# A change to a kernel

A Trainium2 kernel in Tile for eight cores. Each change is traced through the code before it is run; then its result is given, and at the end why.

## The inputs

From the reference program:

~~~python
kernel_name = 'mk_sandwich_d1_jaxref_r4_3a0c24'
~~~

The reference program's inputs, by name, type and shape, before any split over the cores:

~~~text
L0_attn_x: bfloat16 [16, 1024, 256]
L0_attn_Wq: bfloat16 [256, 256]
L0_attn_Wk: bfloat16 [256, 256]
L0_attn_Wv: bfloat16 [256, 256]
L0_attn_Wo: bfloat16 [256, 256]
L0_attn_lambda_q1: bfloat16 [8]
L0_attn_lambda_k1: bfloat16 [8]
L0_attn_lambda_q2: bfloat16 [8]
L0_attn_lambda_k2: bfloat16 [8]
L0_attn_subln_g: bfloat16 [16]
L0_ffn_gate_w: bfloat16 [32, 256]
L0_ffn_gate_b: bfloat16 [32]
L0_ffn_w1: bfloat16 [32, 257, 1024]
L0_ffn_w2: bfloat16 [32, 1025, 256]
~~~

## The kernel

This version passes the check below.

~~~python
import math
import ml_dtypes
import numpy as np
import concourse.bass as bass
import concourse.tile as tile
from concourse import mybir
from concourse.kernels.custom_comms.mesh import tile_mesh_einops_device
BF = mybir.dt.bfloat16
F32 = mybir.dt.float32
F16 = mybir.dt.float16
I16 = mybir.dt.int16
ACT = mybir.ActivationFunctionType
ALU = mybir.AluOpType
AX = mybir.AxisListType
GROUPS = [list(range(8))]
S = 1024
NT = 8
D = 256
LAMBDA_INIT = 0.8 - 0.6 * math.exp(-0.3 * 12)
EPS = 1e-5
SC = 128.0 * math.log2(math.e)
EXP_BIAS = float(round(127 * 128 - 128 * math.log2(1.5 * 1.0009)))
DVE_STEPS = (1, 6, 9, 14)
FREQ = np.array([1.0, 10.0, 100.0, float.fromhex("0x1.f40002p+9")], np.float32)
SAFE = 60.0
def input_shard_spec():
    ax = ("core_a", "core_b", "hbm")
    return {
        "L0_attn_x": (ax, None, None),
        "L0_ffn_w1": (ax, None, None),
        "L0_ffn_w2": (ax, None, None),
    }
def rope_tables():
    p = np.arange(128)
    col = np.arange(S)
    tok = (col % 128) * 8 + col // 128
    ang = (tok.astype(np.float32)[None, :] * FREQ[(p % 8) // 2][:, None]).astype(np.float32)
    ang = ang.astype(np.float64)
    return np.cos(ang).astype(np.float16), np.sin(ang).astype(np.float16)
def kernel(tc: tile.TileContext, ins: dict, outs: list) -> None:
    from contextlib import ExitStack
    with ExitStack() as ctx:
        _kernel(ctx, tc, ins, outs)
def _kernel(ctx, tc, ins, outs):
    nc = tc.nc
    V, A, G, PE = nc.vector, nc.scalar, nc.gpsimd, nc.tensor
    x_in = ins["L0_attn_x"]
    w1_in, w2_in = ins["L0_ffn_w1"], ins["L0_ffn_w2"]
    out = outs[0]
    const = ctx.enter_context(tc.sbuf_pool(name="const", bufs=1))
    pb = ctx.enter_context(tc.sbuf_pool(name="pb", bufs=2))
    pp = ctx.enter_context(tc.sbuf_pool(name="pp", bufs=11))
    wk = ctx.enter_context(tc.sbuf_pool(name="wk", bufs=2))
    ps_sc = ctx.enter_context(tc.psum_pool(name="ps_sc", bufs=3))
    ps_acc = ctx.enter_context(tc.psum_pool(name="ps_acc", bufs=1))
    ps_m = ctx.enter_context(tc.psum_pool(name="ps_m", bufs=1))
    def inline(arr, name):
        return nc.inline_tensor(np.ascontiguousarray(arr), name=name)
    xs = [pb.tile([128, NT, D], BF, name="xt") for _ in range(2)]
    xv = [x_in[b, :, :].rearrange("(p t) d -> p t d", p=128) for b in range(2)]
    for h in range(4):
        nc.sync.dma_start(out=xs[0][:, 2 * h : 2 * h + 2], in_=xv[0][:, 2 * h : 2 * h + 2])
    wq = {}
    ident = const.tile([128, 128], BF, name="ident")
    for nm in ("Wk", "Wq", "Wv", "Wo"):
        w = const.tile([128, 2, D], BF, name="w_" + nm)
        nc.scalar.dma_start(out=w[:], in_=ins["L0_attn_" + nm][:, :].rearrange("(k p) n -> p k n", p=128))
        wq[nm] = w
        if nm == "Wk":
            nc.scalar.dma_start(out=ident[:], in_=inline(np.eye(128).astype(ml_dtypes.bfloat16), "c_ident")[:, :])
    cos_np, sin_np = rope_tables()
    cosT = const.tile([128, S], F16, name="cosT")
    sinT = const.tile([128, S], F16, name="sinT")
    nc.sync.dma_start(out=cosT[:], in_=inline(cos_np, "c_cos")[:, :])
    nc.sync.dma_start(out=sinT[:], in_=inline(sin_np, "c_sin")[:, :])
    p_ = np.arange(128)
    misc_np = np.zeros((128, 8), np.float32)
    for j in range(4):
        misc_np[:, j] = np.where((p_ % 32) // 8 == j, SC / math.sqrt(8.0), 0.0)
    cmisc = const.tile([128, 8], F32, name="cmisc")
    nc.sync.dma_start(out=cmisc[:], in_=inline(misc_np, "c_misc")[:, :])
    oneh_np = np.zeros((4, 4, 32), np.float32)
    for a in range(4):
        oneh_np[a, a, :] = 1.0
    oneh = const.tile([4, 4, 32], BF, name="oneh")
    nc.sync.dma_start(out=oneh[:], in_=inline(oneh_np.astype(ml_dtypes.bfloat16), "c_oneh")[:, :, :])
    blk = const.tile([128, 16], BF, name="blk")
    blk_np = (p_[:, None] // 8 == np.arange(16)[None, :]).astype(ml_dtypes.bfloat16)
    nc.sync.dma_start(out=blk[:], in_=inline(blk_np, "c_blk")[:, :])
    mhalf = const.tile([128, 16], F32, name="mhalf")
    V.memset(mhalf[:], -0.5)
    lamv = const.tile([128, 4, 8], BF, name="lamv")
    for i, nm in enumerate(("lambda_q1", "lambda_k1", "lambda_q2", "lambda_k2")):
        nc.sync.dma_start(out=lamv[:, i, :], in_=ins["L0_attn_" + nm][:].partition_broadcast(128))
    gsub = const.tile([128, 1], BF, name="gsub")
    for r in range(8):
        nc.gpsimd.dma_start(out=gsub[16 * r : 16 * r + 16, :], in_=ins["L0_attn_subln_g"][:].unsqueeze(1))
    gw = const.tile([32, D], BF, name="gw")
    nc.sync.dma_start(out=gw[:], in_=ins["L0_ffn_gate_w"][:, :])
    gb = const.tile([32, 1], BF, name="gb")
    nc.sync.dma_start(out=gb[:], in_=ins["L0_ffn_gate_b"][:].unsqueeze(1))
    gbf = const.tile([32, 1], F32, name="gbf")
    V.tensor_copy(gbf[:], gb[:])
    w1s = const.tile([128, 4, 2, 1024], BF, name="w1s")
    w2s = const.tile([128, 4, 8, D], BF, name="w2s")
    b1s = const.tile([4, 1024], BF, name="b1s")
    b2s = const.tile([4, D], BF, name="b2s")
    def load_ffn(after):
        for a in range(4):
            V.tensor_copy(w1s[0:1, a, 0, 0:1], after)
            V.tensor_copy(w2s[0:1, a, 0, 0:1], after)
            nc.sync.dma_start(out=w1s[:, a], in_=w1_in[a, 0:256, :].rearrange("(k p) h -> p k h", p=128))
            nc.sync.dma_start(out=w2s[:, a], in_=w2_in[a, 0:1024, :].rearrange("(k p) h -> p k h", p=128))
        nc.sync.dma_start(out=b1s[:], in_=w1_in[:, 256, :])
        nc.sync.dma_start(out=b2s[:], in_=w2_in[:, 1024, :])
    wr = {}
    for nm in ("Wq", "Wk"):
        w = const.tile([128, 2, D], BF, name="wr_" + nm)
        V.tensor_scalar_mul(w[:, :, 0::2], wq[nm][:, :, 1::2], -1.0)
        V.tensor_copy(w[:, :, 1::2], wq[nm][:, :, 0::2])
        wr[nm] = w
    st_ = {"wide": True, "now": 0}
    def mt(shape, dtype, name):
        if st_["wide"]:
            return ps_sc.tile(shape, dtype, name=name, tag="sc")
        return ps_m.tile(shape, dtype, name=name, tag="m")
    late = {}
    def setup_late():
        gs = const.tile([128, 1], F32, name="gs")
        V.tensor_scalar_mul(gs[:], gsub[:], 1.0 - LAMBDA_INIT)
        wo = const.tile([128, 2, D], BF, name="wo")
        V.tensor_scalar_mul(wo[:], wq["Wo"][:], gs[:])
        lp = const.tile([128, 2, 8], F32, name="lp")
        V.tensor_tensor(lp[:], lamv[:, 0::2, :], lamv[:, 1::2, :], ALU.mult)
        ls = const.tile([128, 2], F32, name="ls")
        V.tensor_reduce(ls[:], lp[:], AX.X, ALU.add)
        le = const.tile([128, 2], F32, name="le")
        A.activation(le[:], ls[:], ACT.Exp)
        nlam = const.tile([128, 1], F32, name="nlam")
        V.tensor_tensor(nlam[:], le[:, 1:2], le[:, 0:1], ALU.subtract)
        V.tensor_scalar_add(nlam[:], nlam[:], -LAMBDA_INIT)
        gwT = const.tile([128, 2, 32], BF, name="gwT")
        gp = mt([128, 2, 32], BF, "gp")
        for k in range(2):
            PE.transpose(gp[:, k, :], gw[:, 128 * k : 128 * k + 128], ident[:32, :32])
        V.tensor_copy(gwT[:], gp[:])
        late.update(wo=wo, nlam=nlam, gwT=gwT)
    def rstd_of(mv, n):
        ve = wk.tile([128, NT], F32, name="ve", bufs=4)
        G.tensor_scalar(ve[:, :n], mv[:, :, 1], EPS, None, ALU.add)
        rs = wk.tile([128, NT], F32, name="rs", bufs=4)
        G.tensor_tensor(rs[:, :n], ve[:, :n], mhalf[:, :n], ALU.pow)
        return rs
    def ln_stats(src, n):
        mv = wk.tile([128, NT, 2], F32, name="mv", bufs=4)
        for t in range(n):
            st = wk.tile([128, 6], F32, name="st", bufs=4)
            V.bn_stats(st[:], src(t))
            V.bn_aggr(mv[:, t, :], st[:])
        return mv[:, :n, :], rstd_of(mv[:, :n, :], n)
    class Batch:
        pass
    HOLD, EVAC, WAIT = -1, -2, -3
    def par(*gens):
        live = [[g, 0] for g in gens]
        while live:
            if st_["wide"]:
                live.append(live.pop(0))
            it = next((it for it in live if it[1] <= st_["now"]), None)
            if it:
                try:
                    n = next(it[0]) or 1
                    while n < 0 and not st_["wide"]:
                        yield n
                        n = next(it[0]) or 1
                    it[1] = st_["now"] + max(n, 1) - 1
                except StopIteration:
                    live.remove(it)
                    continue
            yield
    def prep_ln(B, b):
        xt = xs[b]
        B.xn = pb.tile([128, NT, D], BF, name="xn", tag="xn", bufs=1)
        for h in range(4):
            mv, rs = ln_stats(lambda t: xt[:, 2 * h + t, :], 2)
            yield 2
            for t in range(2):
                eng = G if t and st_["wide"] else V
                eng.tensor_scalar(
                    B.xn[:, 2 * h + t, :], xt[:, 2 * h + t, :], mv[:, t, 0:1], rs[:, t : t + 1], ALU.subtract, ALU.mult
                )
            yield
    def load_x1():
        V.tensor_copy(xs[1][0:1, 0, 0:1], Bs[0].kT[0:1, 0, 0:1])
        nc.sync.dma_start(out=xs[1][:], in_=xv[1])
        yield 4
    def prep_xT(B):
        B.xT = pb.tile([128, 2, S], BF, name="xT", bufs=1)
        for t2 in range(4):
            tp = mt([128, 2, 2, 128], BF, "tp")
            for k in range(2):
                for t in range(2):
                    PE.transpose(tp[:, k, t, :], B.xn[:, 2 * t2 + t, 128 * k : 128 * k + 128], ident[:])
            yield EVAC
            V.tensor_copy(B.xT[:, :, 256 * t2 : 256 * t2 + 256], tp[:].rearrange("p k t c -> p k (t c)"))
            yield
    def prep_qk(B, c):
        if c == 0:
            B.kT = pb.tile([128, 2, S], BF, name="kT")
            B.qm = []
            B.big = pb.tile([128, 2, 2, 4], F32, name="big")
            G.memset(B.big[:], 0.0)
        wide = st_["wide"]
        qc = pb.tile([128, 4, S], BF, name="qm", bufs=4)
        B.qm.append(qc)
        n = 512 if wide else 256
        order = [(nm, h) for nm in ("Wk", "Wq") for h in range(S // n)]
        if wide:
            order = [("Wk", 0), ("Wq", 0), ("Wk", 1), ("Wq", 1)]
        add = V if wide else G
        for nm, h in order:
            sl = slice(n * h, n * h + n)
            ts = []
            pa = mt([128, 2, n], F32, "pa")
            for z, w in ((0, wq[nm]), (1, wr[nm])):
                for k in range(2):
                    PE.matmul(pa[:, z, :], w[:, k, 128 * c : 128 * c + 128], B.xT[:, k, sl], start=(k == 0), stop=(k == 1))
                if z == 0:
                    yield HOLD
            yield EVAC
            for z, tab in ((0, cosT), (1, sinT)):
                t1 = wk.tile([128, n], F32, name="t1", bufs=3)
                V.tensor_tensor(t1[:], pa[:, z, :], tab[:, sl], ALU.mult)
                ts.append(t1)
            if nm == "Wk":
                add.tensor_tensor(B.kT[:, c, sl], ts[0][:], ts[1][:], ALU.add)
            else:
                qT = wk.tile([128, n], BF, name="qT", bufs=2)
                yield
                V.tensor_tensor(qT[:], ts[0][:], ts[1][:], ALU.add)
                V.tensor_reduce(B.big[:, c, 1, h : h + 1], qT[:], AX.X, ALU.max, apply_absolute_value=True)
                for j in range(4):
                    V.tensor_scalar_mul(qc[:, j, sl], qT[:], cmisc[:, j : j + 1])
            yield
    def guard(B):
        for c in range(2):
            V.tensor_reduce(B.big[:, c, 0, 0:1], B.kT[:, c, :], AX.X, ALU.max, apply_absolute_value=True)
            yield
        red = wk.tile([128, 2, 2], F32, name="red", bufs=1)
        V.tensor_reduce(red[:], B.big[:], AX.X, ALU.max)
        pr = wk.tile([128, 2, 128], BF, name="pr", bufs=1)
        for c in range(2):
            V.tensor_tensor(
                pr[:, c, :],
                red[:, c, 0:1].broadcast_to([128, 128]),
                red[:, c, 1:2].broadcast_to([128, 128]),
                ALU.mult,
            )
        yield 2
        pg = mt([128, 2, 16], F32, "pg")
        for c in range(2):
            PE.matmul(pg[:, c, :], pr[:, c, :], blk[:], start=True, stop=True)
        yield EVAC
        mx = wk.tile([128, 1], F32, name="mx", bufs=1)
        V.tensor_reduce(mx[:], pg[:].rearrange("p c g -> p (c g)"), AX.X, ALU.max)
        V.tensor_scalar(mx[:], mx[:], SAFE * math.sqrt(8.0), None, ALU.is_le)
        B.unsafe = pb.tile([128, 1], mybir.dt.int32, name="unsafe")
        V.tensor_scalar(B.unsafe[:], mx[:], 0.5, None, ALU.is_lt)
        yield
    def fallback():
        for B, tag in zip(Bs, ("xn", "xT")):
            B.slow = pb.tile([128, NT, D], BF, name="slow" + tag, tag=tag, bufs=1)
            G.memset(B.slow[:], 0.0)
        either = wk.tile([1, 1], mybir.dt.int32, name="either", bufs=1)
        V.tensor_tensor(either[:], Bs[0].unsafe[0:1, :], Bs[1].unsafe[0:1, :], ALU.max)
        yield 4
        reg = nc.values_load(either[0:1, 0:1], min_val=0, max_val=1)
        yield 2
        with tc.If(reg > 0):
            for B in Bs:
                attention_with_max(B)
        yield
    def attention_with_max(B):
        with tc.For_i(0, 2, 1) as jj:
            with tc.For_i(0, NT, 1) as t:
                for c in range(2):
                    qd = wk.tile([128, 2, 128], BF, name="qd", bufs=1)
                    for jl in range(2):
                        V.tensor_copy(qd[:, jl : jl + 1, :], B.qm[c][:, bass.ds(2 * jj + jl, 1), bass.ds(128 * t, 128)])
                    for i in range(4):
                        vd = wk.tile([128, NT, 17], BF, name="vd", bufs=1)
                        V.tensor_copy(vd[:], B.va[:, :, bass.ds(17 * (8 * c + 2 * i) + 17 * jj, 17)])
                        oo = wk.tile([128, 2, 17], F32, name="oo", bufs=1)
                        for jl in range(2):
                            s = ps_sc.tile([128, 2, 512], F32, name="s", tag="sc")
                            for x in range(2):
                                PE.matmul(
                                    s[:, x, :],
                                    qd[32 * i : 32 * i + 32, jl, :],
                                    B.kT[32 * i : 32 * i + 32, c, 512 * x : 512 * x + 512],
                                    start=True,
                                    stop=True,
                                )
                            nm = wk.tile([128, 1], F32, name="nmx", bufs=1)
                            V.tensor_reduce(nm[:], s[:], AX.XY, ALU.max)
                            V.tensor_scalar_mul(nm[:], nm[:], -1.0 / SC)
                            Ps = wk.tile([128, 2, 512], I16, name="Ps", tag="ex_m", bufs=1)
                            A.activation(Ps[:].bitcast(BF), s[:], ACT.Exp, bias=nm[:], scale=1.0 / SC)
                            Pf = Ps[:].bitcast(BF).rearrange("p a b -> p (a b)")
                            tp = mt([128, NT, 128], BF, "tps")
                            for kt in range(NT):
                                PE.transpose(tp[:, kt, :], Pf[:, 128 * kt : 128 * kt + 128], ident[:])
                            PT = wk.tile([128, 2, 512], I16, name="PT", tag="ex_e", bufs=1)
                            Tf = PT[:].bitcast(BF).rearrange("p a b -> p (a b)")
                            V.tensor_copy(Tf, tp[:].rearrange("p k q -> p (k q)"))
                            po = ps_sc.tile([128, 17], F32, name="pos", tag="sc")
                            for kt in range(NT):
                                PE.matmul(po[:], Tf[:, 128 * kt : 128 * kt + 128], vd[:, kt, :], start=(kt == 0), stop=(kt == NT - 1))
                            V.tensor_copy(oo[:, jl, :], po[:])
                        rc = wk.tile([128, 2], F32, name="rcs", bufs=1)
                        V.reciprocal(rc[:].unsqueeze(2), oo[:, :, 16:17])
                        V.tensor_scalar_mul(rc[:, 1:2], rc[:, 1:2], late["nlam"][:])
                        for jl in range(2):
                            V.tensor_scalar_mul(oo[:, jl, 0:16], oo[:, jl, 0:16], rc[:, jl : jl + 1])
                        V.tensor_tensor(oo[:, 0, 0:16], oo[:, 0, 0:16], oo[:, 1, 0:16], ALU.add)
                        V.tensor_tensor(oo[:, 1, 0:16], oo[:, 0, 0:16], oo[:, 0, 0:16], ALU.mult)
                        ss = wk.tile([128, 1], F32, name="sss", bufs=1)
                        V.tensor_reduce(ss[:], oo[:, 1, 0:16], AX.X, ALU.add)
                        G.tensor_scalar(ss[:], ss[:], 1.0 / 16.0, EPS, ALU.mult, ALU.add)
                        G.tensor_tensor(ss[:], ss[:], mhalf[:, 0:1], ALU.pow)
                        V.tensor_scalar_mul(
                            B.slow[:, bass.ds(t, 1), bass.ds(16 * jj + 16 * (8 * c + 2 * i), 16)],
                            oo[:, 0:1, 0:16],
                            ss[:],
                        )
    def prep_v(B):
        B.va = pb.tile([128, NT, 288], BF, name="va")
        vh = B.va[:, :, 0:272].rearrange("p t (h e) -> p t h e", e=17)
        eng = V if st_["wide"] else G
        eng.memset(vh[:, :, :, 16:17], 1.0)
        eng.memset(B.va[:, :, 272:288], 0.0)
        for t in range(NT):
            pv = mt([128, D], F32, "pv")
            for k in range(2):
                PE.matmul(pv[:], B.xT[:, k, 128 * t : 128 * t + 128], wq["Wv"][:, k, :], start=(k == 0), stop=(k == 1))
            yield EVAC
            V.tensor_copy(vh[:, t, :, 0:16], pv[:].rearrange("p (h e) -> p h e", e=16))
            yield
    def normalise(B, hf, c, jj, oTs):
        T = mt([128, 2, 4, 128], BF, "T")
        for jl in range(2):
            for t in range(4):
                PE.transpose(T[:, jl, t, :], oTs[jl][:, 128 * t : 128 * t + 128], ident[:])
            if jl == 0:
                yield HOLD
        yield EVAC
        Tv = T[:].rearrange("p j t (i e) -> p (j t i) e", i=4)
        rc = wk.tile([128, 32], F32, name="rc")
        V.reciprocal(rc[:].unsqueeze(2), Tv[:, :, 16:17])
        V.tensor_scalar_mul(rc[:, 16:32], rc[:, 16:32], late["nlam"][:])
        o = wk.tile([128, 32, 16], F32, name="o", tag="o")
        V.tensor_tensor(o[:], Tv[:, :, 0:16], rc[:].unsqueeze(2).broadcast_to([128, 32, 16]), ALU.mult)
        a = wk.tile([128, 16, 16], F32, name="a")
        G.tensor_tensor(a[:], o[:, 0:16, :], o[:, 16:32, :], ALU.add)
        sq = o[:, 0:16, :]
        G.tensor_tensor(sq, a[:], a[:], ALU.mult)
        yield 3
        ss = wk.tile([128, 16], F32, name="ss")
        V.tensor_reduce(ss[:], sq, AX.X, ALU.add)
        G.tensor_scalar(ss[:], ss[:], 1.0 / 16.0, EPS, ALU.mult, ALU.add)
        rm = wk.tile([128, 16], F32, name="rm")
        G.tensor_tensor(rm[:], ss[:], mhalf[:], ALU.pow)
        G.tensor_tensor(
            B.anv[:, 4 * hf : 4 * hf + 4, c, :, jj, :],
            a[:].rearrange("p (t i) e -> p t i e", t=4),
            rm[:].rearrange("p (t i) -> p t i", t=4).unsqueeze(3).broadcast_to([128, 4, 4, 16]),
            ALU.mult,
        )
        yield
    def post_alloc(B):
        B.x1 = pb.tile([128, NT, D], F32, name="x1", bufs=1)
        B.xg = pb.tile([128, NT, D], BF, name="xg", bufs=1)
        B.lgs = pb.tile([32, S], F32, name="lgs", bufs=1)
        B.W = pb.tile([32, S], BF, name="W", bufs=1)
    def post(B, b, hf):
        while bk.urgent:
            yield WAIT
        I32 = mybir.dt.int32
        V.copy_predicated(
            B.an[:, 4 * hf : 4 * hf + 4, :].rearrange("p t d -> p (t d)").bitcast(I32),
            B.unsafe[:].broadcast_to([128, 2 * D]),
            B.slow[:, 4 * hf : 4 * hf + 4, :].rearrange("p t d -> p (t d)").bitcast(I32),
        )
        if hf == 0:
            post_alloc(B)
        yield from par(*[post_pair(B, b, 4 * hf + 2 * t2) for t2 in range(2)])
    def normal(dst, src, mv, rs):
        if not st_["wide"]:
            for t in range(2):
                V.tensor_scalar(dst[:, t, :], src[:, t, :], mv[:, t, 0:1], rs[:, t : t + 1], ALU.subtract, ALU.mult)
            return
        nmr = wk.tile([128, 2], F32, name="nmr", bufs=4)
        V.scalar_tensor_tensor(nmr[:], mv[:, :, 0], -1.0, rs[:, :2], ALU.mult, ALU.mult)
        for t in range(2):
            A.activation(dst[:, t, :], src[:, t, :], ACT.Identity, scale=rs[:, t : t + 1], bias=nmr[:, t : t + 1])
    def norm_add(po, dst, other, tmp=None):
        tmp = dst if tmp is None else tmp
        if st_["wide"]:
            mv, rs = ln_stats(lambda t: po[:, t, :], 2)
            yield
            normal(tmp, po, mv, rs)
            yield
            V.tensor_tensor(dst, tmp, other, ALU.add)
        else:
            V.tensor_copy(tmp, po[:])
            mv, rs = ln_stats(lambda t: tmp[:, t, :], 2)
            yield 3
            normal(tmp, tmp, mv, rs)
            G.tensor_tensor(dst, tmp, other, ALU.add)
    def post_pair(B, b, t0):
        tp = mt([128, 2, 2, 128], BF, "tpa")
        for k in range(2):
            for t in range(2):
                PE.transpose(tp[:, k, t, :], B.an[:, t0 + t, 128 * k : 128 * k + 128], ident[:])
        aT = wk.tile([128, 2, 2, 128], BF, name="aT")
        yield EVAC
        V.tensor_copy(aT[:], tp[:])
        yield
        po = mt([128, 2, D], F32, "po")
        for t in range(2):
            for k in range(2):
                PE.matmul(po[:, t, :], aT[:, k, t, :], late["wo"][:, k, :], start=(k == 0), stop=(k == 1))
            if t == 0:
                yield HOLD
        x1 = B.x1[:, t0 : t0 + 2, :]
        yield EVAC
        yield from norm_add(po, x1, xs[b][:, t0 : t0 + 2, :])
        yield 3
        mv, rs = ln_stats(lambda t: x1[:, t, :], 2)
        yield 3
        normal(B.xg[:, t0 : t0 + 2, :], x1, mv, rs)
        yield 2
        tg = mt([128, 2, 2, 128], BF, "tpg")
        for k in range(2):
            for t in range(2):
                PE.transpose(tg[:, k, t, :], B.xg[:, t0 + t, 128 * k : 128 * k + 128], ident[:])
        gT = wk.tile([128, 2, 256], BF, name="gT")
        yield EVAC
        V.tensor_copy(gT[:], tg[:].rearrange("p k t c -> p k (t c)"))
        yield
        pl = mt([32, 256], F32, "pl")
        for k in range(2):
            PE.matmul(pl[:], late["gwT"][:, k, :], gT[:, k, :], start=(k == 0), stop=(k == 1))
        yield EVAC
        V.tensor_scalar(B.lgs[:, 128 * t0 : 128 * t0 + 256], pl[:], gbf[:], None, ALU.add)
        yield
    def moe(B, b):
        bg = pb.tile([32, 2, S], F32, name="bg", tag="qm", bufs=4)
        rep, pe = bg[:, 0, :], bg[:, 1, :]
        lgs = B.lgs[:]
        m8 = wk.tile([32, 8], F32, name="m8")
        V.max(m8[:], lgs)
        V.match_replace(rep, m8[:], lgs, -3.0e38)
        nm = wk.tile([32, 1], F32, name="nm")
        V.tensor_scalar_mul(nm[:], m8[:, 0:1], -1.0)
        ssum = wk.tile([32, 1], F32, name="ssum")
        A.activation(pe, lgs, ACT.Exp, bias=nm[:], accum_out=ssum[:])
        yield 1
        V.tensor_tensor(rep, rep, lgs, ALU.not_equal)
        yield 3
        rsm = wk.tile([32, 1], F32, name="rsm")
        V.reciprocal(rsm[:], ssum[:])
        V.scalar_tensor_tensor(B.W[:], pe, rsm[:], rep, ALU.mult, ALU.mult)
        yield 2
        wt = wk.tile([128, NT, 32], BF, name="wt", bufs=1)
        wp = mt([128, NT, 32], BF, "wp")
        for t in range(NT):
            PE.transpose(wp[:, t, :], B.W[:, 128 * t : 128 * t + 128], ident[:32, :32])
        yield EVAC
        V.tensor_copy(wt[:], wp[:])
        yield
        pm = mt([32, D], F32, "pm")
        for t in range(NT):
            PE.matmul(pm[:], wt[:, t, :], B.xg[:, t, :], start=(t == 0), stop=(t == NT - 1))
            if t % 2 and t < 7:
                yield HOLD
        mg = wk.tile([32, D], BF, name="mg", bufs=1)
        yield EVAC
        V.tensor_copy(mg[:], pm[:])
        mr = wk.tile([32, D], BF, name="mr", bufs=1)
        tile_mesh_einops_device(tc, mr[:], mg[:], rearrange="R (S a) c -> S (R a) c", sizes={"a": 4}, replica_groups=GROUPS)
        yield 5
        mT = wk.tile([128, 2, 4, 32], BF, name="mT", bufs=1)
        G.memset(mT[:], 0.0)
        tp = mt([128, 2, 32], BF, "tpr")
        for k in range(2):
            PE.transpose(tp[:, k, :], mr[:, 128 * k : 128 * k + 128], ident[:32, :32])
        yield EVAC
        V.tensor_copy(mT[:, :, :, 0:8].rearrange("p k a r -> p k r a"), tp[:].rearrange("p k (r a) -> p k r a", a=4))
        yield 2
        hs = wk.tile([128, S], BF, name="hs", bufs=1)
        for q in range(4):
            sl = slice(256 * q, 256 * q + 256)
            ph = mt([128, 256], F32, "ph")
            for k in range(2):
                for a in range(4):
                    PE.matmul(ph[32 * a : 32 * a + 32, :], mT[:, k, a, :], w1s[:, a, k, sl], start=(k == 0), stop=False)
            for a in range(4):
                PE.matmul(ph[32 * a : 32 * a + 32, :], oneh[:, a, :], b1s[:, sl], start=False, stop=True)
            yield EVAC
            V.tensor_copy(hs[:, sl], ph[:])
            yield
        yield 1
        A.activation(hs[:], hs[:], ACT.Gelu)
        yield 3
        hT = wk.tile([128, 8, 128], BF, name="hT", bufs=1)
        for q in range(2):
            th = mt([128, 4, 128], BF, "th")
            for k in range(4):
                PE.transpose(th[:, k, :], hs[:, 128 * (4 * q + k) : 128 * (4 * q + k) + 128], ident[:])
            yield EVAC
            V.tensor_copy(hT[:, 4 * q : 4 * q + 4, :], th[:])
            yield
        yield 1
        po2 = mt([128, D], F32, "po2")
        for k in range(8):
            for a in range(4):
                PE.matmul(po2[32 * a : 32 * a + 32, :], hT[:, k, 32 * a : 32 * a + 32], w2s[:, a, k, :], start=(k == 0), stop=False)
            if k % 2:
                yield HOLD
        for a in range(4):
            PE.matmul(po2[32 * a : 32 * a + 32, :], oneh[:, a, :], b2s[:], start=False, stop=True)
        os_ = wk.tile([128, D], BF, name="os_", bufs=1)
        yield EVAC
        V.tensor_copy(os_[:], po2[:])
        oall = wk.tile([32, D], BF, name="oall", bufs=1)
        with tc.collective(replica_groups=GROUPS, shared_outs=[oall[:]], sems=1) as cc:
            (recv,) = cc.sems
            inc = 0
            for a in range(4):
                inc += cc.remote_dma_broadcast_einops(
                    oall[a::4, :], os_[32 * a : 32 * a + 8, :], remote_sem=recv, rearrange="R S c -> S R c"
                )
            cc.wait_inc(recv, inc, acquire=[oall[:]])
        yield 5
        y = pb.tile([128, NT, D], BF, name="y", tag="xn", bufs=1)
        yield from par(*[final(B, b, y, oall, w) for w in range(2)])
    def final(B, b, y, oall, w):
        for t2 in (w, w + 2):
            po = mt([128, 2, D], F32, "po")
            for t in range(2):
                tt = 2 * t2 + t
                PE.matmul(po[:, t, :], B.W[:, 128 * tt : 128 * tt + 128], oall[:], start=True, stop=True)
            yo = wk.tile([128, 2, D], F32, name="yo")
            yield EVAC
            yield from norm_add(po, y[:, 2 * t2 : 2 * t2 + 2, :], B.x1[:, 2 * t2 : 2 * t2 + 2, :], yo[:])
            emit(b, y, t2)
            yield
    ov = out[:, :, :].rearrange("(r b) (p t) d -> b p r t d", b=2, p=128)
    def emit(b, y, h2):
        tl = slice(2 * h2, 2 * h2 + 2)
        ev = pb.tile([128, 8, 2, D], BF, name="ev", tag="qm", bufs=4)
        tile_mesh_einops_device(
            tc,
            ev[:].rearrange("p r t d -> p r (t d)"),
            y[:, tl].rearrange("p t d -> p (t d)"),
            repeat="R p c -> S p R c",
            replica_groups=GROUPS,
        )
        for r in range(8):
            q = nc.scalar if st_["wide"] and r % 2 else nc.sync
            q.dma_start(out=ov[b, :, r, tl], in_=ev[:, r])
    class Background:
        def __init__(self):
            self.q = []
            self.urgent = []
            self.side = []
            self.ready = {"q": 0, "urgent": 0, "side": 0}
            self.held = None
            self.evac = False
        def start(self):
            if self.held and self.evac:
                self.step()
        def add(self, gen, front=False):
            (self.urgent if front else self.q).append(gen)
        def step(self, names=("urgent", "q", "side")):
            for name in (self.held,) if self.held else names:
                gens = getattr(self, name)
                if self.ready[name] > st_["now"] and not self.held:
                    continue
                while gens:
                    try:
                        n = next(gens[0]) or 1
                    except StopIteration:
                        print("BGDONE", gens[0].gi_code.co_name if hasattr(gens[0],"gi_code") else "", name, len(bk_log))
                        gens.pop(0)
                        self.held = None
                        continue
                    if n == WAIT:
                        break
                    self.held = name if n < 0 else None
                    self.evac = n == EVAC
                    self.ready[name] = st_["now"] + n - 1
                    return
        def drain(self, gen):
            while gen in self.q:
                self.ready = dict.fromkeys(self.ready, 0)
                self.step(("q", "side"))
    bk_log = []
    bk = Background()
    def attention_step_qk(B, n, hf, c, j, kt):
        out_ = []
        scs = [ps_sc.tile([128, 2, 512], F32, name="sc", tag="sc") for _ in range(2)]
        for i in range(4):
            PE.matmul(
                scs[i // 2][:, i % 2, :],
                B.kT[32 * i : 32 * i + 32, c, 128 * kt : 128 * kt + 128],
                B.qm[c][32 * i : 32 * i + 32, j, 512 * hf : 512 * hf + 512],
                start=True,
                stop=True,
            )
        todo = None
        for u, sc in enumerate(scs):
            P = pp.tile([128, 2, 512], BF, name="P")
            if u and n % 16 in DVE_STEPS:
                t = wk.tile([128, 2, 512], I16, name="ex_t", bufs=1)
                V.tensor_scalar(t[:], sc[:], EXP_BIAS, 0.0, ALU.add, ALU.max)
                todo = (P, t)
            else:
                A.activation(P[:], sc[:], ACT.Exp, scale=1.0 / SC)
            out_.append(P)
        return out_, todo
    def exp_dve(P, t):
        m = wk.tile([128, 2, 512], I16, name="ex_m", bufs=1)
        e = wk.tile([128, 2, 512], I16, name="ex_e", bufs=1)
        V.tensor_scalar(m[:], t[:], 0x007F, 0x3F00, ALU.bitwise_and, ALU.bitwise_or)
        V.tensor_scalar(e[:], t[:], 0x7F80, None, ALU.bitwise_and)
        V.tensor_tensor(m[:].bitcast(BF), t[:].bitcast(BF), m[:].bitcast(BF), ALU.mult)
        V.tensor_tensor(P[:], e[:].bitcast(BF), m[:].bitcast(BF), ALU.add)
    def attention_step_pv(B, acc, c, j, kt, Ps):
        for i in range(4):
            H = c * 8 + 2 * i + j // 2
            PE.matmul(
                acc[32 * i : 32 * i + 32, :], B.va[:, kt, 17 * H : 17 * H + 32], Ps[i // 2][:, i % 2, :], start=(kt == 0), stop=(kt == NT - 1)
            )
    def run(gen):
        for _ in gen:
            pass
    Bs = [Batch(), Batch()]
    run(prep_ln(Bs[0], 0))
    run(prep_xT(Bs[0]))
    run(prep_qk(Bs[0], 0))
    run(prep_v(Bs[0]))
    setup_late()
    st_["wide"] = False
    need = {}
    def later(key, *gens):
        need[key] = gens[-1]
        for g in gens:
            bk.add(g)
    def when(ready, gen):
        while not ready():
            yield WAIT
        yield from gen
    def mark(gen, B, name):
        yield from gen
        B.done.add(name)
    for B in Bs:
        B.done = set()
    later((0, 1), mark(prep_qk(Bs[0], 1), Bs[0], "qk"))
    later((1, 0), when(lambda: "ln" in Bs[1].done, prep_xT(Bs[1])), prep_qk(Bs[1], 0), prep_v(Bs[1]))
    later((1, 1), mark(prep_qk(Bs[1], 1), Bs[1], "qk"), when(lambda: all("guard" in B.done for B in Bs), fallback()))
    bk.side += [load_x1(), mark(prep_ln(Bs[1], 1), Bs[1], "ln")]
    bk.side += [when(lambda B=B: "qk" in B.done, mark(guard(B), B, "guard")) for B in Bs]
    steps = [
        (b, hf, c, j, kt)
        for b in range(2)
        for hf in range(2)
        for c in range(2)
        for j in range(4)
        for kt in range(NT)
    ]
    LAG = 4
    with tc.manual_schedule(engines={mybir.EngineType.PE, mybir.EngineType.DVE}):
        pend = []
        oTs = []
        acc = ended = todo = None
        seen = set()
        for n in range(len(steps) + LAG):
            st_["now"] = n
            if ended:
                ended()
                ended = None
            bk_log.append(n)
            bk.start()
            if todo:
                exp_dve(*todo)
                todo = None
            if n < len(steps):
                b, hf, c, j, kt = steps[n]
                if (b, c) in need and (b, c) not in seen:
                    seen.add((b, c))
                    bk.drain(need[(b, c)])
                Ps, todo = attention_step_qk(Bs[b], n, hf, c, j, kt)
                pend.append((steps[n], Ps))
            if n == 8:
                load_ffn(pend[0][1][0][0:1, 0, 0:1])
            if n >= LAG:
                (b, hf, c, j, kt), Ps = pend.pop(0)
                B = Bs[b]
                if kt == 0:
                    acc = ps_acc.tile([128, 512], F32, name="acc")
                    if j == 0 and c == 0 and hf == 0:
                        B.an = pb.tile([128, NT, D], BF, name="an")
                        B.anv = B.an[:].rearrange("p t (c i jj e) -> p t c i jj e", c=2, i=4, jj=2)
                attention_step_pv(B, acc, c, j, kt, Ps)
                if kt == NT - 1:
                    def ended(acc=acc, B=B, b=b, hf=hf, c=c, j=j):
                        oT = wk.tile([128, 512], BF, name="oT", bufs=4)
                        V.tensor_copy(oT[:], acc[:])
                        oTs.append(oT)
                        if j % 2:
                            bk.add(normalise(B, hf, c, j // 2, oTs[-2:]), front=True)
                            if j == 3 and c == 1:
                                bk.add(post(B, b, hf))
                                if hf == 1:
                                    bk.add(moe(B, b))
            if not ended:
                bk.step()
        ended()
    st_["wide"] = True
    bk.held = None
    while bk.urgent:
        st_["now"] += 100
        bk.step(("urgent",))
    bk.q = [par(*bk.q[:-1])] + bk.q[-1:]
    while bk.urgent or bk.held or bk.q or bk.side:
        st_["now"] += 100
        bk.step()
~~~

## The check

Each version is built for the chip and then run in the instruction-level simulator with its race detector on. The run must end, and the outputs must be finite and agree with the reference within bounds. A version can fail by a data race, a semaphore race, a deadlock, NaN or inf, wrong values, a read of memory that it has not written, or a refusal by the build. The simulator fills memory that was never written with NaN and refuses most reads of bytes that still belong to an earlier tile. Tile gives a tile its slot at its first write; tiles of one tag take their slots in the order in which the code first writes them, while other ready work may be reordered; a deadlock over slots is found when the kernel is built.

## Change 1, to the kernel above

~~~diff
--- before.py
+++ after.py
@@ -5,6 +5,8 @@
 import concourse.tile as tile
 from concourse import mybir
 from concourse.kernels.custom_comms.mesh import tile_mesh_einops_device
+from concourse.libnrt import PhysicalAddress
+from concourse.replica_groups import get_dma_mask_from_physical, logical_to_physical_core_id
 BF = mybir.dt.bfloat16
 F32 = mybir.dt.float32
 F16 = mybir.dt.float16
@@ -544,8 +546,13 @@
             cc.wait_inc(recv, inc, acquire=[oall[:]])
         yield 5
         y = pb.tile([128, NT, D], BF, name="y", tag="xn", bufs=1)
-        yield from par(*[final(B, b, y, oall, w) for w in range(2)])
-    def final(B, b, y, oall, w):
+        if not st_["wide"]:
+            yield from par(*[final(B, b, y, oall, w) for w in range(2)])
+            return
+        evs = [pb.tile([128, 8, 2, D], BF, name="ev", tag="qm", bufs=4) for _ in range(4)]
+        with tc.collective(replica_groups=GROUPS, shared_outs=[ev[:] for ev in evs], sems=4) as cc:
+            run(par(*[final(B, b, y, oall, w, (cc, evs)) for w in range(2)]))
+    def final(B, b, y, oall, w, direct=None):
         for t2 in (w, w + 2):
             po = mt([128, 2, D], F32, "po")
             for t in range(2):
@@ -554,9 +561,38 @@
             yo = wk.tile([128, 2, D], F32, name="yo")
             yield EVAC
             yield from norm_add(po, y[:, 2 * t2 : 2 * t2 + 2, :], B.x1[:, 2 * t2 : 2 * t2 + 2, :], yo[:])
-            emit(b, y, t2)
+            if direct:
+                emit_direct(b, y, t2, *direct)
+            else:
+                emit(b, y, t2)
             yield
     ov = out[:, :, :].rearrange("(r b) (p t) d -> b p r t d", b=2, p=128)
+    def emit_direct(b, y, h2, cc, evs):
+        ev = evs[h2]
+        piece = y[:, 2 * h2 : 2 * h2 + 2]
+        for arm in tc.SwitchCoreId([mybir.EngineType.Pool], n=128):
+            rank = arm.logical % 8
+            if rank:
+                root = PhysicalAddress.from_phys(logical_to_physical_core_id(arm.logical - rank))
+                cc.remote_dma(
+                    ev[:, rank].rearrange("p t d -> p (t d)"),
+                    piece.rearrange("p t d -> p (t d)"),
+                    remote_sem=cc.sems[h2],
+                    pid=root.pnc,
+                    routing_id=root.rid,
+                    dma_engine_mask=get_dma_mask_from_physical(arm.pa.phys, root.phys),
+                )
+            else:
+                cc.wait_entry_barrier(synchronizes=[ev[:]])
+                inc = 0
+                for r in range(1, 8):
+                    src = logical_to_physical_core_id(arm.logical + r)
+                    inc += get_dma_mask_from_physical(src, arm.pa.phys).bit_count()
+                cc.wait_inc(cc.sems[h2], inc, acquire=[ev[:]])
+        tl = slice(2 * h2, 2 * h2 + 2)
+        for r in range(8):
+            q = nc.scalar if r % 2 else nc.sync
+            q.dma_start(out=ov[b, :, r, tl], in_=ev[:, r] if r else piece)
     def emit(b, y, h2):
         tl = slice(2 * h2, 2 * h2 + 2)
         ev = pb.tile([128, 8, 2, D], BF, name="ev", tag="qm", bufs=4)
~~~

### Trace

1. The hunks in order.
   - Imports: `PhysicalAddress`, `get_dma_mask_from_physical`, `logical_to_physical_core_id`. No buffer is touched.
   - End of `moe`: while not wide, the old `par` of two `final` generators runs. When wide, four `ev` tiles of tag `qm` (bufs=4) are made and one collective is opened with `shared_outs` of all four and `sems=4`. Both `final` generators run to the end inside it.
   - `final`: a new argument `direct` selects `emit_direct` or `emit`.
   - `emit_direct`: a per-core switch on Pool. Ranks 1 to 7 send `piece` into `ev[:, rank]`, and rank 0 waits on `cc.sems[h2]`. Eight DMAs to `ov` follow the switch.

2. New names. `evs` is built before `final` runs, `cc` comes from the `with`, and `direct` is `(cc, evs)`, unpacked by `*direct` in the order `cc, evs`. `ov` is assigned in the enclosing function before any generator reaches the tail. `final` uses t2 = 0, 2 for w=0 and 1, 3 for w=1, so h2 takes 0 to 3 once each and each `ev` and semaphore serves one h2. The names bind.

3. Which batches go direct? `bk.add(moe(B, b))` comes at hf=1, c=1, j=3. For b=0 that is after step 255 or so, with about 256 steps left; its position when `st_["wide"] = True` is reached depends on the queue. For b=1 it is queued by the last `ended()` calls, so it runs after the flag is set. Batch 1 is direct for certain; batch 0 would be expected through `emit`. If batch 0 were late, `run` would finish its block before returning, so two direct collectives would not be interleaved.

4. Space and slots of tag `qm`. `qc` is 4*1024*2 = 8192 bytes, `bg` is 2*1024*4 = 8192, and `ev` is 8*2*256*2 = 8192. The tag does not grow. Do four live tiles deadlock on four slots? Before them come the four `qm` tiles, `bg` of batch 0, its four `ev`, then `bg` of batch 1. The last access to batch 1's `bg` is `V.scalar_tensor_tensor(B.W[:], pe, rsm[:], rep, ...)`, far ahead of `evs`. Batch 0's `ev` tiles are last read by their output DMAs. All four slots can therefore come free, and nothing after `evs` asks for a fifth.

5. `y` and the PSUM tiles. `y` still has tag `xn`, bufs=1, [128, 8, 256] bf16. The slot's earlier users are batch 1's `xn`, `Bs[0].slow`, and batch 0's `y`. The change leaves that sequence as it was. `po` is [128, 2, 256] F32 = 2048 bytes, one bank, from `ps_sc` when wide. Its matmuls and `norm_add` are unchanged. No new operand of Pool or a DMA is in PSUM: `piece` and `ev` are both SBUF.

6. Send shapes. `piece = y[:, 2*h2 : 2*h2+2]` flattens to [128, 512]; `ev[:, rank]` is [128, 2, 256], also [128, 512]. For rank=1, h2=0 the bytes are 1024 to 2047 of ev 0; for rank=4 they are 4096 to 5119; for rank=7, 7168 to 8191. Seven senders hit disjoint slices, each inside the tile. Does `ev[:, 0]` get written? No sender has rank 0, and rank 0 uses `piece` in place of it, so on the root that slot is never read.

7. Semaphore count on the root. For each h2 the sum runs over r=1..7 of the bit count of the mask from the source to the root. Each sender passes the mask computed with the same order of arguments, source then root. The two sides therefore name the same masks, and each semaphore is used for a single h2, so a different piece cannot satisfy its wait. How `remote_dma` counts an increment per engine is in lines that are not printed.

8. Can the ranks wait on each other for ever? The root takes `cc.wait_entry_barrier(synchronizes=[ev[:]])` and then the receive wait; the senders' own part in the barrier is inside `remote_dma` and the collective, which are not printed. Each sender's data depends only on its own `final`, with `oall` already acquired. No cycle can be read from the printed lines. The root's piece comes from the same program, so issue order on Pool is h2 in one order on every core.

9. The eight output DMAs. The loop `for r in range(8)` stands after the switch, outside both arms, so it runs on every core:
   `q.dma_start(out=ov[b, :, r, tl], in_=ev[:, r] if r else piece)`.
   On core 0, h2=0: r=0 reads `piece`, r=1 reads ev[:, 1], r=7 reads ev[:, 7], after `acquire=[ev[:]]`. All of these are written.
   On core 3, h2=0: r=0 reads core 3's own `piece`. r=1 reads ev[:, 1] of core 3's SBUF. Who writes those bytes there? The sends carry `pid=root.pnc, routing_id=root.rid`, and `root` is `arm.logical - rank`, which is core 0. Core 3's arm contains only its outgoing `remote_dma`. No instruction writes into core 3's `ev`.

10. Does something else fill it? The removed call for this path, `tile_mesh_einops_device(... repeat="R p c -> S p R c")`, was what delivered each core's y to all eight, and it is skipped when `direct` is set. `shared_outs` declares the tiles but no printed line stores data in them. The `wait_inc` that acquires `ev` is in the `else` arm only. So on ranks 1 to 7 the DMAs of r=1..7, for all four h2, read `ev` with no write before them: 28 reads per core.

11. What do those bytes hold? The four slots earlier held `qc` tiles, batch 0's `ev` and batch 1's `bg`. They are therefore bytes of an earlier tile, not a fresh area, and the simulator refuses such a read. This does not depend on timing: no ordering supplies a writer. Had the read been let through, the seven other cores' batch 1 output would be stale, and their row r=0 would contain their own `piece` instead of rank 0's. Which cores' outputs are compared is not printed, so the value failure is less sure than the read.

12. DMA against the sender's `piece`. Both the outgoing `remote_dma` and the r=0 DMA read `y`; reads do not conflict. The output columns `ov[b, :, r, tl]` are disjoint over r and h2, so no two output DMAs overlap in DRAM.

13. Weighing. Slots, shapes and the receive counts hold as far as printed. The fault met first, and on every schedule, is the read of `ev[:, 1..7]` on the seven non-root cores, where nothing has written the tile. Wrong or stale outputs on those cores come behind it. The doubt left is whether the unseen collective marks `ev` as owned on every core and whether only rank 0 is compared. The forecast is a refused read of memory not written under that tile.

Verdict before the run: it reads memory that it has not written, or goes out of bounds (chance of passing: 20 in 100).

### Result

The version read memory that it had not written, or went out of bounds.

~~~text
concourse.bass_interp.WorkerFailure: Worker process crashed during simulation: 2 (exit code 1), 3 (exit code 1), 4 (exit code 1), 5 (exit code 1), 6 (exit code 1), 7 (exit code 1), 8 (exit code 1)
Worker 2 raised RuntimeError: Attempt to read data for sbuf tensor ev_7493 (id: 1322) accessed memory that's potentially conflicting with
- ev_6777 (line 598, id: 1194)
~~~

## Why change 1 failed

Another version passed the same check. Against the failing version:

~~~diff
--- before.py
+++ after.py
@@ -570,7 +570,7 @@
     def emit_direct(b, y, h2, cc, evs):
         ev = evs[h2]
         piece = y[:, 2 * h2 : 2 * h2 + 2]
-        for arm in tc.SwitchCoreId([mybir.EngineType.Pool], n=128):
+        for arm in tc.SwitchCoreId([mybir.EngineType.Pool, mybir.EngineType.SP], n=128):
             rank = arm.logical % 8
             if rank:
                 root = PhysicalAddress.from_phys(logical_to_physical_core_id(arm.logical - rank))
@@ -589,10 +589,9 @@
                     src = logical_to_physical_core_id(arm.logical + r)
                     inc += get_dma_mask_from_physical(src, arm.pa.phys).bit_count()
                 cc.wait_inc(cc.sems[h2], inc, acquire=[ev[:]])
-        tl = slice(2 * h2, 2 * h2 + 2)
-        for r in range(8):
-            q = nc.scalar if r % 2 else nc.sync
-            q.dma_start(out=ov[b, :, r, tl], in_=ev[:, r] if r else piece)
+                tl = slice(2 * h2, 2 * h2 + 2)
+                for r in range(8):
+                    nc.sync.dma_start(out=ov[b, :, r, tl], in_=ev[:, r] if r else piece)
     def emit(b, y, h2):
         tl = slice(2 * h2, 2 * h2 + 2)
         ev = pb.tile([128, 8, 2, D], BF, name="ev", tag="qm", bufs=4)
~~~

In wide mode `emit_direct` replaces `emit` for batch 1. Every sender passes `pid=root.pnc, routing_id=root.rid`, so only rank 0's `ev` is filled. The loop holding `in_=ev[:, r] if r else piece` stands after the `SwitchCoreId` arms, so all eight cores run it. On each of ranks 1 to 7, 7 × 4 = 28 reads have no writer in their tile.

The slots are recycled under tag `qm`. The message names ev_6777 as the conflicting tile. Counted from the hunk header, its "line 598" is `ev = pb.tile(...)` inside `emit`, so it is likely a batch 0 `ev`. The crashed workers 2 to 8 fit ranks 1 to 7. In the passing kernel, `emit`'s `repeat="R p c -> S p R c"` pushed every piece to every core first.

The repair moves `tl` and the loop into rank 0's arm, lists SP in the switch and issues all eight DMAs on `nc.sync`. This removes the unwritten reads rather than hiding them, while ranks 1 to 7 then store no batch 1 rows.

The rule, refusal of bytes of an earlier tile, comes from the check's description and the message. By the code, a chip would store stale rows from ranks 1 to 7 (not run). The repaired version passes although ranks 1 to 7 store no batch 1 rows, so the check does not need those rows from them.

The trace in hindsight. Steps 9 to 11 decided it: the loop runs on every core, while sends target only the root.

Step 3 is false: "after step 255 or so, with about 256 steps left". `steps` has 2·2·2·4·8 = 256 entries; batch 0's last is index 127, its `ended()` is called at n = 132, and 128 of the 260 trips remain from there. Step 8 is false in "then the receive wait": `cc.wait_inc` only declares a count and holds no engine; later reads of `ev` wait. Step 5's list of the earlier users of the `xn` slot leaves out batch 0's own `xn`, which changes nothing here.

Steps 7 and 8 rested on unprinted `remote_dma` lines. The result settles the doubt whether `shared_outs` makes `ev` readable on the other ranks: it does not. The line of ev_6777 also confirms an `emit` call before the direct path.

To carry over. When a broadcast to all cores becomes a send to one root, check that each read of the receive buffer is confined to the root's arm; code after the switch's join runs on every core, over a reused slot that only the root has had filled.
